# A change to a kernel

A Trainium2 kernel in raw Bass. Each change is traced through the code before it is run; then its result is given, and at the end why.

## The inputs

From the reference program:

~~~python
kernel_name = 'mk_seq_preln_d1_jaxref_r4_4a358e'
~~~

The reference program's inputs, by name, type and shape:

~~~text
L0_attn_x: float32 [32, 512, 256]
L0_attn_attn_norm_w: float32 [1, 256]
L0_attn_ffn_norm_w: float32 [1, 256]
L0_attn_Wq: float32 [1, 256, 256]
L0_attn_Wk: float32 [1, 256, 64]
L0_attn_Wv: float32 [1, 256, 64]
L0_attn_Wo: float32 [1, 256, 256]
L0_attn_Wg: float32 [1, 256, 688]
L0_attn_Wu: float32 [1, 256, 688]
L0_attn_Wd: float32 [1, 688, 256]
L0_attn_m_norm_w: float32 [3, 256]
L0_attn_Win: float32 [3, 256, 512]
L0_attn_conv_w: float32 [3, 256, 4]
L0_attn_conv_b: float32 [3, 256]
L0_attn_Wx: float32 [3, 256, 288]
L0_attn_A_log: float32 [3, 256, 16]
L0_attn_Dp: float32 [3, 256]
L0_attn_Wout: float32 [3, 256, 256]
L0_ffn_Wg: float32 [8, 256]
L0_ffn_ln_scale: float32 [8, 256]
L0_ffn_ln_bias: float32 [8, 256]
L0_ffn_W1: float32 [8, 256, 64]
L0_ffn_b1: float32 [8, 64]
L0_ffn_W2: float32 [8, 64, 256]
L0_ffn_b2: float32 [8, 256]
~~~

## The kernel

This version passes the check below. Parts that the changes do not touch are left out, as marked.

~~~python
from contextlib import ExitStack
import concourse.bass as bass
from concourse import mybir
F32 = mybir.dt.float32
BF16 = mybir.dt.bfloat16
ALU = mybir.AluOpType
ACT = mybir.ActivationFunctionType
AX = mybir.AxisListType
P = 128
EPS_RMS = 1e-6
EPS_LN = 1e-5
MASKED = -1e30
def layered_block_kernel(nc, x, attn_norm_w, ffn_norm_w, Wq, Wk, Wv, Wo, Wg, Wu, Wd, m_norm_w, Win, conv_w,
                         conv_b, Wx, A_log, Dp, Wout, gate_W, ln_scale, ln_bias, W1, b1, W2, b2, out):
    B, T, D = x.shape
    HF = D // P
    NC = T // P
    NH, HD = 16, D // 16
    NKV = Wk.shape[2] // HD
    NL = Win.shape[0]
    NS = A_log.shape[2]
    KC = conv_w.shape[2]
    FF = Wg.shape[2]
    FT = -(-FF // P)
    FR = FF - (FT - 1) * P
    NE, _, EH = W1.shape
    ET = NE * EH // P
    G = NS // 2
    SCALE = float(HD) ** -0.5
    PRODUCTS = [(0, 0), (0, 1), (1, 0), (1, 1), (0, 2), (2, 0)]
    KR = len(PRODUCTS) * HD
    ctx = ExitStack()
    with ctx:
        def sb(name, shape, dt=F32):
            return ctx.enter_context(nc.sbuf_tensor(name, shape, dt))
        sems = []
        def sem(name):
            s = ctx.enter_context(nc.semaphore(name))
            sems.append(s)
            return s
# ... lines 41 to 47 left out
        wo = sb("wo", [P, NKV, D])
# ... lines 49 to 74 left out
        res = sb("res", [P, HF, T])
        tA = sb("tA", [P, HF, T])
        tB = sb("tB", [P, HF, T])
        rs = sb("rs", [P, T])
        xbp = sb("xbp", [P, HF, KC - 1 + T])
        delta = xbp[:, :, KC - 1:KC - 1 + T]
        sz = sb("sz", [P, HF, T])
        xc = sb("xc", [P, HF, T])
# ... lines 83 to 86 left out
        cs = [sb(f"cs{k}", [P, 2, T]) for k in range(2)]
        hid = decay[0]
        x0t = cs[0]
        lg = sb("lg", [P, NC, NE])
        lmx = sb("lmx", [P, NC, 1])
        oh = sb("oh", [P, NC, NE])
        oht = sz[0:NE, 0, :]
        ohtb = sz[:, 1, :].bitcast(BF16)[0:NE, 0:T]
        hres = sb("hres", [P, HF, T])
        hA = sb("hA", [P, HF, T])
        xio = hA[:].rearrange("p h t -> p (h t)").rearrange("p (c d) -> p c d", c=NC)
        hxn = sb("hxn", [P, HF, T])
        x0h = hxn
        hrs = sb("hrs", [P, T])
# ... lines 101 to 105 left out
        vp = sb("vp", [P, NC, NKV, 2 * HD])
        prob = sb("prob", [P, 4 * (2 * T - P)])
        rest = prob[:, 0:3 * T].rearrange("p (h t) -> p h t", t=T)
        mx = sb("mx", [P, NC, NH])
        negm = parts[0:NH, 0, 0, :]
        qk_dram = nc.dram_tensor("qk_parts", [3, (HF + 1) * P, T], BF16).ap()
        x0_dram = nc.dram_tensor("x_by_feature", [B, P, HF * T], F32).ap()
        nm_dram = nc.dram_tensor("neg_max", [NH, T], BF16).ap()
        gb = prob[:, 0:FT * T].rearrange("p (m t) -> p m t", t=T)
        def prob_of(s):
            return prob[:, 4 * T:] if s % 2 else prob[:, 0:4 * T]
        def gate_tile(m):
            return gb[:, m, :]
        hb = ctx.enter_context(nc.psum_tensor("hb", [P, 3, T], F32))
        bb = ctx.enter_context(nc.psum_tensor("bb", [P, 2, T], F32))
        cbk = ctx.enter_context(nc.psum_tensor("cbk", [P, T], F32))
        yb = ctx.enter_context(nc.psum_tensor("yb", [P, 2, T], F32))
# ... lines 123 to 164 left out
            def _(sp):
                sp.wait_ge(s_zero, 1)
                for dst, src in loads:
                    with nc.allow_non_contiguous_dma(reason="small columns, once"):
                        sp.dma_start(dst, src).then_inc(s_load, 16)
# ... lines 170 to 172 left out
                def link(ins):
                    count[0] += 1
                    ins.then_inc(s_pool0, 1)
                    pool.wait_ge(s_pool0, count[0])
                def select(t, fill, cond, base, pattern, row):
                    link(pool.affine_select(out=t, in_=t, compare_op=cond, fill=fill, base=base,
                                            pattern=pattern, channel_multiplier=row))
# ... lines 180 to 191 left out
            def _(act):
                act.wait_ge(s_load, 16 * len(loads))
                act.activation(aneg[:], aneg[:], ACT.Exp).then_inc(s_ae, 1)
            @block.tensor
            def _(pe):
                pe.wait_ge(s_load, 16 * len(loads))
                for m in range(ET):
                    for h in range(HF):
                        last = pe.matmul(cbk[:, m * NE:(m + 1) * NE], w1[:, h, m * P:(m + 1) * P],
                                         lnb[:, h, :], start=(h == 0), stop=(h == HF - 1))
                last.then_inc(s_b1, 1)
# ... lines 203 to 205 left out
                def link(ins):
                    count[0] += 1
                    ins.then_inc(s_dve0, 1)
                    dve.wait_ge(s_dve0, count[0])
# ... lines 210 to 246 left out
        t_res = sem("t_res")
        t_sq = sem("t_sq")
        t_stat = sem("t_stat")
        t_ln = sem("t_ln")
        t_rs = sem("t_rs")
        t_cen = sem("t_cen")
        t_xn = sem("t_xn")
        t_xb = sem("t_xb")
        t_z = sem("t_z")
        t_xbp = sem("t_xbp")
        t_conv = sem("t_conv")
        t_xc = sem("t_xc")
        t_bc = sem("t_bc")
        t_dl = sem("t_dl")
        t_split = sem("t_split")
        t_abs = sem("t_abs")
        t_delta = sem("t_delta")
        t_u = sem("t_u")
        b_ready = sem("b_ready")
# ... lines 266 to 275 left out
        t_out = sem("t_out")
        e_x0 = sem("e_x0")
        e_lg = sem("e_lg")
# ... lines 279 to 293 left out
        h_cen = sem("h_cen")
        h_x0w = sem("h_x0w")
        h_sq = sem("h_sq")
        h_stat = sem("h_stat")
        h_ln = sem("h_ln")
        h_rs = sem("h_rs")
        h_xn = sem("h_xn")
        h_q = sem("h_q")
# ... lines 302 to 331 left out
        MAXB = [[(0, 0), (P, 2)], [(0, 3)], [(0, 1)]]
        EXPB = [[[0], [1], [2], [3]], [[0], [1], [2], [3]], [[0, 1], [2, 3]], [[0, 1, 2, 3]]]
        EXPN = [len(b) for b in EXPB]
        NB = 3
        def exp_unit(s):
            return sum(EXPN) * (s // NC) + sum(EXPN[0:s % NC])
        PL = 2 * G + 4
        POINTS = NL * PL + 10
        ATTEND = [(s, part) for s in range(NH) for part in range(2 if s % NC < 2 else 1)]
        HEAD = ([("load",), ("centre",), ("var",), ("scale",), ("ms",), ("norm",)]
                + [("q", j) for j in range(3)] + [("qk",), ("mid",), ("v",)]
                + [("max", h) for h in range(NH)] + [("maxrow",)]
                + [("attend", s, part) for s, part in ATTEND] + [("last",)]
                + [("wo", j) for j in range(HF)] + [("fms",), ("fnorm",)]
                + [("gate", m) for m in range(FT)] + [("silu",)] + [("up", m) for m in range(FT)]
                + [("down", m) for m in range(FT)])
        PLACE = [0, 1, 2, 3, 4, 5, 6, 7, 8, 9, 10, 11, 14, 15, 16, 17, 18, 19, 20, 21, 21, 22, 22, 23, 24, 25, 26, 27, 28, 30, 31, 32, 33, 34, 35, 36, 37, 38, 39, 40, 41, 42, 43, 44, 45, 46, 47, 48, 49, 50, 51, 52, 53, 54, 55, 56, 57, 58, 59, 60, 60, 61, 61, 62, 63, 64, 65, 66, 67, 68, 68, 68, 68, 69, 69, 69, 69]
        assert len(PLACE) == len(HEAD) and list(PLACE) == sorted(PLACE)
        BESIDE = [[w for w, p in zip(HEAD, PLACE) if p == point] for point in range(POINTS)]
        def scans(k):
            return k + 1 + k // G + 1
        def turn(head, tail):
            do_h, do_t = head is not None, tail is not None
            def beside(point, steps):
                if do_h:
                    for name, *which in BESIDE[point]:
                        if name in steps:
                            steps[name](*which)
# ... lines 360 to 392 left out
            def pe_program(pe):
                def project(dst, w, src, cols, n=P, stop=True):
                    for h in range(HF):
                        last = pe.matmul(dst, w[:, h, cols:cols + n], src[:, h, :], start=(h == 0),
                                         stop=(h == HF - 1))
                    return last
                def stat(dst, src):
                    for h in range(HF):
                        last = pe.matmul(dst, mean_w[:], src[:, h, :], start=(h == 0), stop=(h == HF - 1))
                    return last
                def both(w, src, ready, l, done):
                    for h in range(HF):
                        pe.wait_ge(ready, HF * l + h + 1)
                        for j in range(HF):
                            last = pe.matmul(bb[:, j, :], w[:, h, j * P:(j + 1) * P], src[:, h, :],
                                             start=(h == 0), stop=(h == HF - 1))
                            if h == HF - 1:
                                last.then_inc(done, 1)
                def pre(l):
                    wl = win[:, l]
                    for h in range(HF):
                        pe.wait_ge(t_sq, HF * l + h + 1)
                        last = pe.matmul(yb[:, 0, :], mean_w[:], tA[:, h, :], start=(h == 0), stop=(h == HF - 1))
                    last.then_inc(t_stat, 1)
                    beside(PL * l, steps)
                    both(wl, tB, t_xn, l, t_xb)
                    project(cbk[:], wl, tB, 2 * P)
                    project(yb[:, 1, :], wl, tB, 3 * P).then_inc(t_z, 1)
                def pre_x(l):
                    both(wxd[:, l], xc, t_xc, l, t_dl)
                    project(cbk[0:3 * 2 * NS, :], wxbc[:, l], xc, 0, 3 * 2 * NS).then_inc(t_bc, 1)
                def spread_b(l, g):
                    k = G * l + g
                    if g == 0:
                        pe.wait_ge(t_split, l + 1)
                        pe.wait_ge(t_delta, HF * (l + 1))
                    for j in range(2):
                        if g > 0:
                            pe.wait_ge(b_used, 2 * (k - 1) + j + 1)
                        pe.matmul(bb[:, j, :], selbc[:, 2 * g + j, :], bcs[:], start=True, stop=True
                                  ).then_inc(b_ready, 1)
                def spread_c(l, g, j):
                    n = 2 * g + j
                    if n > 0:
                        pe.wait_ge(c_copied, 2 * G * l + n)
                    pe.matmul(cbk[:], selbc[:, NS + n, :], bcs[:], start=True, stop=True).then_inc(c_ready, 1)
                def sum_states(l, g):
                    k = G * l + g
                    pe.wait_ge(weighed[0], k + 1)
                    pe.matmul(yb[:, 0, :], ident[:], state[k % 3][:, 0, 0, :], start=(g == 0), stop=(g == G - 1))
                    if g < G - 1:
                        pe.wait_ge(weighed[1], (G - 1) * l + g + 1)
                    else:
                        pe.wait_ge(weighed_last, l + 1)
                    for j in range(2):
                        last = pe.matmul(yb[:, 1, :], ident[:], state[k % 3][:, 1, j, :],
                                         start=(g == 0 and j == 0), stop=(g == G - 1 and j == 1))
                    last.then_inc(summed, 1)
                def post(l):
                    both(wout[:, l], tA, t_yg, l, t_out)
                def experts_norm():
                    pe.wait_ge(t_res, HF * (NL + 1) + 1)
                    stat(yb[:, 0, :], x0t).then_inc(t_stat, 1)
                    beside(PL * NL, steps)
                    pe.wait_ge(t_sq, HF * NL + 1)
                    stat(yb[:, 1, :], tA).then_inc(t_stat, 1)
                    beside(PL * NL + 1, steps)
                    pe.wait_ge(t_xn, HF * NL + 1)
                    for c in range(NC):
                        for h in range(HF):
                            last = pe.matmul(cbk[:, c * NE:(c + 1) * NE], tB[:, h, c * P:(c + 1) * P],
                                             gwt[:, h, :], start=(h == 0), stop=(h == HF - 1))
                    last.then_inc(e_lg, 1)
                    pe.wait_ge(t_sq, HF * NL + 2)
                    stat(yb[:, 0, :], tA).then_inc(t_stat, 1)
                def experts():
                    beside(PL * NL + 2, steps)
                    pe.wait_ge(e_oh, 1)
                    for c in range(NC):
                        last = pe.transpose(cbk[0:NE, c * P:(c + 1) * P], oh[:, c, :], ident[:])
                    last.then_inc(e_oht, 1)
                    beside(PL * NL + 3, steps)
                    pe.wait_ge(t_xn, HF * NL + 2)
                    for m in range(ET):
                        if m >= 2:
                            pe.wait_ge(e_gelu, m - 1)
                        project(bb[:, m % 2, :], w1, tB, m * P).then_inc(e_hp, 1)
                        if m == 0:
                            pe.wait_ge(e_ohc, 1)
                        if m >= 2:
                            pe.wait_ge(e_hm, m - 1)
                        pe.matmul(yb[:, m % 2, :], sele[:, m * P:(m + 1) * P], ohtb, start=True,
                                  stop=True).then_inc(e_mask, 1)
                        beside(PL * NL + 4 + m, steps)
                    beside(PL * NL + 8, steps)
                    pe.wait_ge(e_hm, ET)
                    for j in range(2):
                        for m in range(ET):
                            pe.matmul(bb[:, j, :], w2[:, m, j * P:(j + 1) * P],
                                      hid[:, m // 2, m % 2, :], start=(m == 0), stop=False)
                        last = pe.matmul(bb[:, j, :], b2r[:, j * P:(j + 1) * P], oht, start=False, stop=True)
                    last.then_inc(e_w2, 1)
                    beside(PL * NL + 9, steps)
                    pe.wait_ge(e_fin, 1)
                    for b in range(2):
                        for c in range(2):
                            for h in range(HF):
                                last = pe.transpose(yb[:, b, c * D + h * P:c * D + h * P + P],
                                                    tA[:, h, (2 * b + c) * P:(2 * b + c + 1) * P], ident[:])
                        last.then_inc(e_ft, 1)
                def h_load():
                    pe.wait_ge(h_x, 16)
                    for h in range(HF):
                        for c in range(NC):
                            last = pe.transpose(hb[:, h, c * P:(c + 1) * P], xio[:, c, h * P:(h + 1) * P],
                                                ident[:])
                    last.then_inc(h_tr, 1)
                def h_mean():
                    pe.wait_ge(h_x0, 1)
                    stat(hb[:, 2, :], x0h).then_inc(h_stat, 1)
                def h_norm(m, bank):
                    pe.wait_ge(h_sq, m)
                    stat(hb[:, bank, :], hxn).then_inc(h_stat, 1)
                def h_qk(j):
                    pe.wait_ge(h_xn, 1)
                    if j < HF:
                        project(hb[:, j, :], wq, hxn, j * P)
                    else:
                        project(hb[:, 2, :], wk, hxn, 0).then_inc(h_q, 1)
                def h_values():
                    pe.wait_ge(h_lo2, 1)
                    for c in range(NC):
                        for h in range(HF):
                            last = pe.matmul(hb[:, 0, c * 64:(c + 1) * 64], hxn[:, h, c * P:(c + 1) * P],
                                             wv[:, h, :], start=(h == 0), stop=(h == HF - 1))
                    last.then_inc(h_v, 1)
# ... lines 529 to 542 left out
                def h_maxrow():
                    pe.wait_ge(h_mx, NB * NH)
                    for c in range(NC):
                        last = pe.transpose(hb[0:NH, 0, c * P:(c + 1) * P], mx[:, c, :], ident[:])
                    last.then_inc(h_mt, 1)
# ... lines 548 to 564 left out
                def h_weigh(s):
                    a, c = divmod(s, NC)
                    n = T - c * P
                    pe.wait_ge(h_p, exp_unit(s + 1))
                    if c == 0 and a > 0:
                        pe.wait_ge(h_ot, a)
                    v = prob_of(s)
                    for j in range(4):
                        last = pe.matmul(hb[32 * j:32 * j + 32, 2, c * P:T], vp[:, c, a, :],
                                         v[:, j * n:(j + 1) * n], start=(c == 0), stop=(c == NC - 1))
                    last.then_inc(h_pv, 1)
                def h_attn_out(j):
                    pe.wait_ge(h_on, NKV)
                    for a in range(NKV):
                        last = pe.matmul(hb[:, j, :], wo[:, a, j * P:(j + 1) * P], of[:, a, :],
                                         start=(a == 0), stop=(a == NKV - 1))
                    last.then_inc(h_wo, 1)
                def h_ffn_gate(m):
                    n = P if m < FT - 1 else FR
                    if m == 0:
                        pe.wait_ge(h_xn, 2)
                    if m >= 3:
                        pe.wait_ge(h_gc, m - 2)
                    project(hb[0:n, m % 3, :], wg, hxn, m * P, n).then_inc(h_g, 1)
                def h_ffn_up(m):
                    n = P if m < FT - 1 else FR
                    pe.wait_ge(h_gc, FT - 2 + m if m < 3 else FT)
                    if m >= 3:
                        pe.wait_ge(h_h, m - 2)
                    project(hb[0:n, m % 3, :], wu, hxn, m * P, n).then_inc(h_u, 1)
                def h_ffn_down(m):
                    n = P if m < FT - 1 else FR
                    if m == 0:
                        pe.wait_ge(h_h, FT)
                    for j in range(HF):
                        last = pe.matmul(hb[:, j, :], wd[0:n, m, j * P:(j + 1) * P], gate_tile(m)[0:n],
                                         start=(m == 0), stop=(m == FT - 1))
                    if m == FT - 1:
                        last.then_inc(h_wd, 1)
                steps = {"load": h_load, "centre": h_mean, "var": lambda: h_norm(1, 0), "ms": lambda: h_norm(2, 1),
                         "q": h_qk, "v": h_values, "max": h_max, "maxrow": h_maxrow, "attend": h_attend,
                         "last": lambda: h_weigh(NH - 1), "wo": h_attn_out, "fms": lambda: h_norm(3, 2),
                         "gate": h_ffn_gate, "up": h_ffn_up, "down": h_ffn_down}
                if do_t:
                    for l in range(NL):
# ... lines 610 to 634 left out
            def act_program(act):
                def exp_and_log():
                    act.preload_act_table_set("natural_log_exp_and_others")
                def root(dst, src, eps, ln, rs_sem, n):
                    act.activation(dst, src, ACT.Ln, bias=epsc[:, eps:eps + 1]).then_inc(ln, 1)
                    act.wait_ge(ln, n)
                    act.activation(dst, dst, ACT.Exp, scale=-0.5).then_inc(rs_sem, 1)
                def pre(l):
                    for h in range(HF):
                        act.wait_ge(t_res, HF * l + h + 1)
                        act.activation(tA[:, h, :], res[:, h, :], ACT.Square).then_inc(t_sq, 1)
                    act.wait_ge(t_stat, l + 1)
                    root(rs[:], yb[:, 0, :], 0, t_ln, t_rs, l + 1)
                    beside(PL * l, steps)
                    for h in range(HF):
                        act.wait_ge(t_xb, HF * l + h + 1)
                        act.activation(xbp[:, h, KC - 1:KC - 1 + T], bb[:, h, :], ACT.Copy).then_inc(t_xbp, 1)
                    act.wait_ge(t_z, l + 1)
                    act.activation(sz[:, 0, :], cbk[:], ACT.Silu)
                    act.activation(sz[:, 1, :], yb[:, 1, :], ACT.Silu)
                    for h in range(HF):
                        act.wait_ge(t_conv, HF * l + h + 1)
                        act.activation(xc[:, h, :], tA[:, h, :], ACT.Silu).then_inc(t_xc, 1)
                    exp_and_log()
                def softplus(l):
                    for h in range(HF):
                        act.wait_ge(t_dl, HF * l + h + 1)
                        act.activation(tA[:, h, :], bb[:, h, :], ACT.Abs).then_inc(t_abs, 1)
                    for h in range(HF):
                        act.wait_ge(t_abs, 3 * HF * l + h + 1)
                        act.activation(tA[:, h, :], tA[:, h, :], ACT.Exp, scale=-1.0).then_inc(t_abs, 1)
                    for h in range(HF):
                        act.wait_ge(t_abs, 3 * HF * l + HF + h + 1)
                        act.activation(tA[:, h, :], tA[:, h, :], ACT.Ln, bias=epsc[:, 2:3]).then_inc(t_abs, 1)
                def decays(l, g, h):
                    k = G * l + g
                    if g == 0:
                        act.wait_ge(t_delta, HF * l + h + 1)
                    elif k >= 2:
                        act.wait_ge(scanned, scans(k - 2))
                    for j in range(2):
                        last = act.activation(decay[k % 2][:, h, j, 1:T], delta[:, h, 1:T], ACT.Exp,
                                              scale=aneg[:, l, h, 2 * g + j:2 * g + j + 1])
                    last.then_inc(decay_ready, 1)
                def copy_c(l, g, j):
                    k = G * l + g
                    if g >= 2:
                        act.wait_ge(weighed[0], k - 1)
                        act.wait_ge(weighed[1], (G - 1) * l + g - 1)
                    act.wait_ge(c_ready, 2 * k + j + 1)
                    act.activation(cs[k % 2][:, j, :], cbk[:], ACT.Copy).then_inc(c_copied, 1)
                def experts_norm():
                    beside(PL * NL, steps)
                    act.wait_ge(t_cen, 1)
                    act.activation(tA[:], tB[:], ACT.Square).then_inc(t_sq, 1)
                    act.wait_ge(t_stat, NL + 2)
                    root(rs[:], yb[:, 1, :], 1, t_ln, t_rs, NL + 1)
                    beside(PL * NL + 1, steps)
                    act.wait_ge(t_xn, HF * NL + 1)
                    act.activation(tA[:], tB[:], ACT.Square).then_inc(t_sq, 1)
                    act.wait_ge(t_stat, NL + 3)
                    root(rs[:], yb[:, 0, :], 1, t_ln, t_rs, NL + 2)
                def experts():
                    beside(PL * NL + 2, steps)
                    act.wait_ge(e_oht, 1)
                    act.activation(oht, cbk[0:NE, :], ACT.Copy)
                    act.activation(ohtb, cbk[0:NE, :], ACT.Copy).then_inc(e_ohc, 1)
                    beside(PL * NL + 3, steps)
                    for m in range(ET):
                        act.wait_ge(e_hp, m + 1)
                        act.activation(hid[:, m // 2, m % 2, :], bb[:, m % 2, :], ACT.Gelu,
                                       bias=b1c[:, m:m + 1]).then_inc(e_gelu, 1)
                        beside(PL * NL + 4 + m, steps)
                    exp_and_log()
                    beside(PL * NL + 8, steps)
                    beside(PL * NL + 9, steps)
                    fin = state[0][:].rearrange("p h n t -> p (h n t)")
                    for b in range(2):
                        act.wait_ge(e_ft, b + 1)
                        act.activation(fin[:, b * 2 * D:(b + 1) * 2 * D], yb[:, b, :], ACT.Copy
                                       ).then_inc(e_fc, 1)
                def h_load():
                    act.wait_ge(h_tr, 1)
                    act.activation(x0h[:], hb[:, 0:2, :], ACT.Copy).then_inc(h_x0, 1)
                def h_square(src):
                    act.wait_ge(h_x0w, 16)
                    act.activation(hxn[:], src, ACT.Square).then_inc(h_sq, 1)
                def h_root(m, bank, eps):
                    act.wait_ge(h_stat, m + 1)
                    root(hrs[:], hb[:, bank, :], eps, h_ln, h_rs, m)
                def h_var():
                    act.wait_ge(h_cen, 1)
                    h_square(hA[:])
                def h_ms():
                    act.wait_ge(h_cen, 2)
                    h_square(hres[:])
                def h_first():
                    act.wait_ge(h_q, 1)
                    act.activation(parts[:, 0], hb[:], ACT.Copy).then_inc(h_hi, 1)
                def h_mid_():
                    act.wait_ge(h_lo1, 1)
                    act.activation(parts[:, 1], rest, ACT.Copy).then_inc(h_mid, 1)
                def h_values():
                    act.wait_ge(h_v, 1)
                    act.activation(vp[:, :, :, 0:HD], hb[:, 0, 0:NC * 64].rearrange(
                        "p (c g j) -> p c g j", c=NC, g=NKV), ACT.Copy).then_inc(h_vp, 1)
                def h_negmax():
                    act.wait_ge(h_mt, 1)
                    act.activation(negm, hb[0:NH, 0, :], ACT.Copy, scale=-1.0).then_inc(h_nm, 1)
                def h_probs(s, part):
                    c = s % NC
# ... lines 746 to 758 left out
                def h_take(a):
                    act.wait_ge(h_pv, NC * (a + 1))
                    act.activation(of[:, a, :], hb[:, 2, :], ACT.Copy).then_inc(h_ot, 1)
                def h_inv(a):
                    act.wait_ge(h_rw, a + 1)
                    act.activation(hrs[:], hrs[:], ACT.Ln).then_inc(h_dl, 1)
                    act.wait_ge(h_dl, a + 1)
                    act.activation(hrs[:], hrs[:], ACT.Exp, scale=-1.0).then_inc(h_ri, 1)
                def h_last():
                    h_take(NKV - 1)
                    h_inv(NKV - 1)
                def h_fms():
                    act.wait_ge(h_r2, HF)
                    h_square(hres[:])
                def h_gate(m):
                    n = P if m < FT - 1 else FR
                    act.wait_ge(h_g, m + 1)
                    act.activation(gate_tile(m)[0:n], hb[0:n, m % 3, :], ACT.Copy).then_inc(h_gc, 1)
                def h_silu():
                    act.wait_ge(h_gc, FT)
                    act.activation(gb[:, 0:FT - 1], gb[:, 0:FT - 1], ACT.Silu)
                    act.activation(gb[0:FR, FT - 1], gb[0:FR, FT - 1], ACT.Silu).then_inc(h_si, 1)
                    exp_and_log()
                steps = {"load": h_load, "var": h_var, "scale": lambda: h_root(1, 0, 1), "ms": h_ms,
                         "norm": lambda: h_root(2, 1, 0), "qk": h_first, "mid": h_mid_, "v": h_values,
                         "maxrow": h_negmax, "attend": h_probs, "last": h_last, "fms": h_fms,
                         "fnorm": lambda: h_root(3, 2, 0), "gate": h_gate, "silu": h_silu}
                exp_and_log()
                if do_t:
                    for l in range(NL):
# ... lines 789 to 810 left out
            def dve_program(dve):
                own = [0]
                def link(ins):
                    own[0] += 1
                    ins.then_inc(t_own, 1)
                    dve.wait_ge(t_own, own[0])
                def over_halves(v, n=HF):
                    return v.rearrange("p (a t) -> p a t", a=1).broadcast_to([P, n, T])
                def take():
                    for h in range(HF):
                        dve.tensor_copy(res[:, h, :], hres[:, h, :]).then_inc(t_res, 1)
                def pre(l):
                    dve.wait_ge(t_rs, l + 1)
                    for h in range(HF):
                        dve.tensor_tensor(tB[:, h, :], res[:, h, :], rs[:], ALU.mult).then_inc(t_xn, 1)
                    beside(PL * l, steps)
                def conv(l):
                    for h in range(HF):
                        dve.wait_ge(t_xbp, HF * l + h + 1)
                        last = dve.tensor_scalar(tA[:, h, :], xbp[:, h, 0:T], cw[:, l, h, 0:1],
                                                 cb[:, l, h:h + 1], ALU.mult, ALU.add)
                        for k in range(1, KC):
                            link(last)
                            last = dve.scalar_tensor_tensor(out=tA[:, h, :], in0=xbp[:, h, k:k + T],
                                                            scalar=cw[:, l, h, k:k + 1], in1=tA[:, h, :],
                                                            op0=ALU.mult, op1=ALU.add)
                        last.then_inc(t_conv, 1)
                def split(l):
                    dve.wait_ge(t_bc, l + 1)
                    link(dve.tensor_copy(bcs[0:6 * NS, :], cbk[0:6 * NS, :]))
                    link(dve.tensor_tensor(bcr, cbk[0:4 * NS, :], bcs[0:4 * NS, :], ALU.subtract))
                    link(dve.tensor_copy(bcs[0:4 * NS, :], bcr))
                    dve.tensor_tensor(bcs[0:2 * NS, :], bcr[0:2 * NS, :], bcs[0:2 * NS, :],
                                      ALU.subtract).then_inc(t_split, 1)
                    for h in range(HF):
                        dve.wait_ge(t_abs, 3 * HF * l + 2 * HF + h + 1)
                        dve.scalar_tensor_tensor(out=delta[:, h, :], in0=bb[:, h, :], scalar=0.0,
                                                 in1=tA[:, h, :], op0=ALU.max, op1=ALU.add
                                                 ).then_inc(t_delta, 1)
                    for h in range(HF):
                        dve.wait_ge(t_delta, HF * l + h + 1)
                        dve.tensor_tensor(tB[:, h, :], delta[:, h, :], xc[:, h, :], ALU.mult
                                          ).then_inc(t_u, 1)
# ... lines 854 to 874 left out
                def enter(l, g):
                    k = G * l + g
                    if k >= 3:
                        dve.wait_ge(summed, k - 2)
                    for j in range(2):
                        dve.wait_ge(b_ready, 2 * k + j + 1)
                        dve.tensor_tensor(state[k % 3][:, :, j, :], tB[:], over_halves(bb[:, j, :]),
                                          ALU.mult).then_inc(b_used, 1)
                def scan(l, g):
                    k = G * l + g
                    dve.wait_ge(b_used, 2 * k + 2)
                    dve.wait_ge(decay_ready, HF * (k + 1))
                    flat = state[k % 3][:].rearrange("p h n t -> p (h n t)")
                    dve.tensor_tensor_scan(flat, decay[k % 2][:].rearrange("p h n t -> p (h n t)"), flat, 0.0,
                                           ALU.mult, ALU.add).then_inc(scanned, 1)
                def weigh_last(l):
                    k = G * l + G - 1
                    dve.wait_ge(scanned, scans(k))
                    dve.wait_ge(c_copied, 2 * k + 2)
                    v = state[k % 3][:, 1]
                    dve.tensor_tensor(v, v, cs[k % 2][:], ALU.mult).then_inc(weighed_last, 1)
                def post(l):
                    dve.wait_ge(summed, G * (l + 1))
                    beside(PL * l + 3 + 2 * G, steps)
                    for h in range(HF):
                        link(dve.scalar_tensor_tensor(out=tA[:, h, :], in0=xc[:, h, :],
                                                      scalar=dp[:, l, h:h + 1], in1=yb[:, h, :],
                                                      op0=ALU.mult, op1=ALU.add))
                        dve.tensor_tensor(tA[:, h, :], tA[:, h, :], sz[:, h, :], ALU.mult).then_inc(t_yg, 1)
                    for h in range(HF):
                        dve.wait_ge(t_out, HF * l + h + 1)
                        dve.tensor_tensor(res[:, h, :], res[:, h, :], bb[:, h, :], ALU.add).then_inc(t_res, 1)
                def experts_norm():
                    dve.wait_ge(e_x0, 16)
                    dve.wait_ge(t_res, HF * (NL + 1))
                    dve.tensor_tensor(x0t[:], x0t[:], res[:], ALU.add).then_inc(t_res, 1)
                    dve.wait_ge(t_stat, NL + 1)
                    dve.wait_ge(t_res, HF * (NL + 1) + 1)
                    dve.tensor_tensor(tB[:], x0t[:], over_halves(yb[:, 0, :]), ALU.subtract
                                      ).then_inc(t_cen, 1)
                    beside(PL * NL, steps)
                    dve.wait_ge(t_cen, 1)
                    dve.wait_ge(t_rs, NL + 1)
                    dve.tensor_tensor(tB[:], tB[:], over_halves(rs[:]), ALU.mult).then_inc(t_xn, 1)
                def experts_pick():
                    beside(PL * NL + 1, steps)
                    dve.wait_ge(e_lg, 1)
                    link(dve.tensor_copy(lg[:], cbk[:, 0:NC * NE].rearrange("p (c e) -> p c e", c=NC)))
                    link(dve.tensor_reduce(lmx[:], lg[:], AX.X, ALU.max))
                    link(dve.tensor_tensor(lg[:], lg[:], lmx[:].broadcast_to([P, NC, NE]), ALU.is_ge))
                    link(dve.tensor_tensor(lg[:], lg[:], rank_w[:], ALU.mult))
                    link(dve.tensor_reduce(lmx[:], lg[:], AX.X, ALU.max))
                    dve.tensor_tensor(oh[:], lg[:], lmx[:].broadcast_to([P, NC, NE]), ALU.is_equal
                                      ).then_inc(e_oh, 1)
                def experts():
                    beside(PL * NL + 2, steps)
                    dve.wait_ge(t_rs, NL + 2)
                    dve.tensor_tensor(tB[:], tB[:], over_halves(rs[:]), ALU.mult).then_inc(t_xn, 1)
                    beside(PL * NL + 3, steps)
                    for m in range(ET):
                        dve.wait_ge(e_gelu, m + 1)
                        dve.wait_ge(e_mask, m + 1)
                        v = hid[:, m // 2, m % 2, :]
                        dve.tensor_tensor(v, v, yb[:, m % 2, :], ALU.mult).then_inc(e_hm, 1)
                        beside(PL * NL + 4 + m, steps)
                    beside(PL * NL + 8, steps)
                    dve.wait_ge(e_w2, 1)
                    dve.tensor_tensor(tA[:], x0t[:], bb[:], ALU.add).then_inc(e_fin, 1)
                    beside(PL * NL + 9, steps)
                    dve.memset(hid[:, :, :, 0:1], 0.0)
                def h_centre():
                    dve.wait_ge(h_stat, 1)
                    dve.tensor_tensor(hA[:], x0h[:], over_halves(hb[:, 2, :]), ALU.subtract).then_inc(h_cen, 1)
                def h_scale():
                    dve.wait_ge(h_cen, 1)
                    dve.wait_ge(h_rs, 1)
                    dve.tensor_tensor(hres[:], hA[:], over_halves(hrs[:]), ALU.mult).then_inc(h_cen, 1)
                def h_norm():
                    dve.wait_ge(h_cen, 2)
                    dve.wait_ge(h_rs, 2)
                    dve.tensor_tensor(hxn[:], hres[:], over_halves(hrs[:]), ALU.mult).then_inc(h_xn, 1)
                def h_rest():
                    dve.wait_ge(h_hi, 1)
                    dve.tensor_tensor(rest, hb[:], parts[:, 0], ALU.subtract).then_inc(h_lo1, 1)
                def h_third():
                    dve.wait_ge(h_mid, 1)
                    dve.tensor_tensor(parts[:, 2], rest, parts[:, 1], ALU.subtract).then_inc(h_lo2, 1)
                def h_max(h):
                    for b in range(NB):
                        dve.wait_ge(h_s, NB * h + b + 1)
                        for col, c in MAXB[b]:
                            last = dve.tensor_reduce(mx[:, c, h:h + 1], hb[:, b, col:col + (c + 1) * P], AX.X,
                                                     ALU.max)
                        last.then_inc(h_mx, 1)
                def h_sums(a):
                    dve.wait_ge(h_ot, a + 1)
                    if a > 0:
                        dve.wait_ge(h_on, a)
                    dve.stream_shuffle(hrs[:], of[:, a, :], [HD + i % HD for i in range(32)]).then_inc(h_rw, 1)
                def h_normalise(a):
                    dve.wait_ge(h_ri, a + 1)
                    dve.tensor_tensor(of[:, a, :], of[:, a, :], hrs[:], ALU.mult).then_inc(h_on, 1)
                def h_attended(s, part):
                    if part:
                        return
                    if s % NC == 1 and s > NC:
                        h_sums(s // NC - 1)
                    if s % NC == 3 and s > NC:
                        h_normalise(s // NC - 1)
                def h_last():
                    h_sums(NKV - 1)
                    h_normalise(NKV - 1)
                def h_attn_out(j):
                    dve.wait_ge(h_wo, j + 1)
                    dve.tensor_tensor(hres[:, j, :], hres[:, j, :], hb[:, j, :], ALU.add).then_inc(h_r2, 1)
                def h_fnorm():
                    dve.wait_ge(h_rs, 3)
                    dve.wait_ge(h_r2, HF)
                    dve.tensor_tensor(hxn[:], hres[:], over_halves(hrs[:]), ALU.mult).then_inc(h_xn, 1)
                def h_up(m):
                    n = P if m < FT - 1 else FR
                    dve.wait_ge(h_si, 1)
                    dve.wait_ge(h_u, m + 1)
                    v = gate_tile(m)[0:n]
                    dve.tensor_tensor(v, v, hb[0:n, m % 3, :], ALU.mult).then_inc(h_h, 1)
                def h_down(m):
                    if m == FT - 1:
                        dve.wait_ge(h_wd, 1)
                        dve.tensor_tensor(hres[:], hres[:], hb[:, 0:2, :], ALU.add).then_inc(h_r2, 1)
# ... lines 1004 to 1032 left out
            def pool_program(pool):
                for l in range(NL):
                    for g in range(G):
# ... lines 1036 to 1043 left out
                        if g < G - 1:
                            if g == 0:
                                pool.wait_ge(scanned, scans(k))
                            v = state[k % 3][:, 1]
                            pool.tensor_tensor(v, v, cs[k % 2][:], ALU.mult).then_inc(weighed[1], 1)
            with nc.Block() as block:
                block.sync(sp_program)
# ... lines 1051 to 1054 left out
                    block.gpsimd(pool_program)
        turn_sems = sems[setup_sems:]
        def clear():
            for s in turn_sems:
                nc.sync.sem_clear(s)
            nc.all_engine_barrier()
        turn(0, None)
        clear()
# ... lines 1063 to 1067 left out
_INS = ["L0_attn_x", "L0_attn_attn_norm_w", "L0_attn_ffn_norm_w", "L0_attn_Wq", "L0_attn_Wk", "L0_attn_Wv",
# ... lines 1069 to 1071 left out
def kernel(**inputs):
# ... lines 1073 to 1078 left out
    for name in _INS:
        a = _np.ascontiguousarray(inputs[name])
        arrays[f"in_{name}_dram"] = a
        args.append(nc.dram_tensor(f"in_{name}_dram", a.shape, _mybir.dt.from_np(a.dtype), kind="ExternalInput").ap())
    shape = inputs["L0_attn_x"].shape
    args.append(nc.dram_tensor("out_0_dram", shape, _mybir.dt.float32, kind="ExternalOutput").ap())
# ... lines 1085 to 1088 left out
~~~

## The check

Each version is built for the chip and then run in the instruction-level simulator with its race detector on. The run must end, and the outputs must be finite and agree with the reference within bounds. A version can fail by a data race, a semaphore race, a deadlock, NaN or inf, wrong values, a read of memory that it has not written, or a refusal by the build. The simulator fills memory that was never written with NaN and refuses most reads of bytes that still belong to an earlier tile. The race detector takes semaphore waits and drains, with what follows from them, as order. Queue order serves between TensorE's matmuls and transposes, except in the row-tile case below; on another engine it does not order a compute instruction's write after an earlier compute instruction's read, whatever the distance. It also counts as data races, when nothing orders them, two engines on one PSUM bank and 32-partition quadrant, reads included; two matmuls from different row tiles of one tiling mode into one bank and quadrant; and two Pool instructions in which different Q7 cores both read or both write the same 16 partitions, the cores being counted from each operand's start partition. A wait on an engine's compute instruction covers its earlier compute instructions. Most reads of SBUF or PSUM bytes last written under another tensor's name are refused, padding included.

## Change 1, to the kernel above

~~~diff
--- before.py
+++ after.py
@@ -87,6 +87,7 @@
         cs = [sb(f"cs{k}", [P, 2, T]) for k in range(2)]
         hid = decay[0]
         x0t = cs[0]
+        ers = xc[:, 0, :]
         lg = sb("lg", [P, NC, NE])
         lmx = sb("lmx", [P, NC, 1])
         oh = sb("oh", [P, NC, NE])
@@ -106,6 +107,7 @@
         vp = sb("vp", [P, NC, NKV, 2 * HD])
         prob = sb("prob", [P, 4 * (2 * T - P)])
         rest = prob[:, 0:3 * T].rearrange("p (h t) -> p h t", t=T)
+        hms = prob[:, 0:T]
         mx = sb("mx", [P, NC, NH])
         negm = parts[0:NH, 0, 0, :]
         qk_dram = nc.dram_tensor("qk_parts", [3, (HF + 1) * P, T], BF16).ap()
@@ -254,11 +256,13 @@
         t_xb = sem("t_xb")
         t_z = sem("t_z")
         t_xbp = sem("t_xbp")
+        t_zs = sem("t_zs")
         t_conv = sem("t_conv")
         t_xc = sem("t_xc")
         t_bc = sem("t_bc")
         t_dl = sem("t_dl")
         t_split = sem("t_split")
+        t_vr = sem("t_vr")
         t_abs = sem("t_abs")
         t_delta = sem("t_delta")
         t_u = sem("t_u")
@@ -295,6 +299,7 @@
         h_x0w = sem("h_x0w")
         h_sq = sem("h_sq")
         h_stat = sem("h_stat")
+        h_vr = sem("h_vr")
         h_ln = sem("h_ln")
         h_rs = sem("h_rs")
         h_xn = sem("h_xn")
@@ -338,14 +343,14 @@
         PL = 2 * G + 4
         POINTS = NL * PL + 10
         ATTEND = [(s, part) for s in range(NH) for part in range(2 if s % NC < 2 else 1)]
-        HEAD = ([("load",), ("centre",), ("var",), ("scale",), ("ms",), ("norm",)]
+        HEAD = ([("load",), ("centre",), ("var",), ("scale",), ("norm",)]
                 + [("q", j) for j in range(3)] + [("qk",), ("mid",), ("v",)]
                 + [("max", h) for h in range(NH)] + [("maxrow",)]
                 + [("attend", s, part) for s, part in ATTEND] + [("last",)]
                 + [("wo", j) for j in range(HF)] + [("fms",), ("fnorm",)]
                 + [("gate", m) for m in range(FT)] + [("silu",)] + [("up", m) for m in range(FT)]
                 + [("down", m) for m in range(FT)])
-        PLACE = [0, 1, 2, 3, 4, 5, 6, 7, 8, 9, 10, 11, 14, 15, 16, 17, 18, 19, 20, 21, 21, 22, 22, 23, 24, 25, 26, 27, 28, 30, 31, 32, 33, 34, 35, 36, 37, 38, 39, 40, 41, 42, 43, 44, 45, 46, 47, 48, 49, 50, 51, 52, 53, 54, 55, 56, 57, 58, 59, 60, 60, 61, 61, 62, 63, 64, 65, 66, 67, 68, 68, 68, 68, 69, 69, 69, 69]
+        PLACE = [0, 1, 2, 3, 5, 6, 7, 8, 9, 10, 11, 14, 15, 16, 17, 18, 19, 20, 21, 21, 22, 22, 23, 24, 25, 26, 27, 28, 30, 31, 32, 33, 34, 35, 36, 37, 38, 39, 40, 41, 42, 43, 44, 45, 46, 47, 48, 49, 50, 51, 52, 53, 54, 55, 56, 57, 58, 59, 60, 60, 61, 61, 62, 63, 64, 65, 66, 67, 68, 68, 68, 68, 69, 69, 69, 69]
         assert len(PLACE) == len(HEAD) and list(PLACE) == sorted(PLACE)
         BESIDE = [[w for w, p in zip(HEAD, PLACE) if p == point] for point in range(POINTS)]
         def scans(k):
@@ -410,16 +415,17 @@
                                 last.then_inc(done, 1)
                 def pre(l):
                     wl = win[:, l]
+                    both(wl, res, t_res, l, t_xb)
                     for h in range(HF):
                         pe.wait_ge(t_sq, HF * l + h + 1)
                         last = pe.matmul(yb[:, 0, :], mean_w[:], tA[:, h, :], start=(h == 0), stop=(h == HF - 1))
                     last.then_inc(t_stat, 1)
                     beside(PL * l, steps)
-                    both(wl, tB, t_xn, l, t_xb)
-                    project(cbk[:], wl, tB, 2 * P)
-                    project(yb[:, 1, :], wl, tB, 3 * P).then_inc(t_z, 1)
+                    project(cbk[:], wl, res, 2 * P)
+                    project(yb[:, 1, :], wl, res, 3 * P).then_inc(t_z, 1)
                 def pre_x(l):
                     both(wxd[:, l], xc, t_xc, l, t_dl)
+                    pe.wait_ge(t_zs, l + 1)
                     project(cbk[0:3 * 2 * NS, :], wxbc[:, l], xc, 0, 3 * 2 * NS).then_inc(t_bc, 1)
                 def spread_b(l, g):
                     k = G * l + g
@@ -456,15 +462,13 @@
                     beside(PL * NL, steps)
                     pe.wait_ge(t_sq, HF * NL + 1)
                     stat(yb[:, 1, :], tA).then_inc(t_stat, 1)
-                    beside(PL * NL + 1, steps)
-                    pe.wait_ge(t_xn, HF * NL + 1)
+                    pe.wait_ge(t_cen, 1)
                     for c in range(NC):
                         for h in range(HF):
                             last = pe.matmul(cbk[:, c * NE:(c + 1) * NE], tB[:, h, c * P:(c + 1) * P],
                                              gwt[:, h, :], start=(h == 0), stop=(h == HF - 1))
                     last.then_inc(e_lg, 1)
-                    pe.wait_ge(t_sq, HF * NL + 2)
-                    stat(yb[:, 0, :], tA).then_inc(t_stat, 1)
+                    beside(PL * NL + 1, steps)
                 def experts():
                     beside(PL * NL + 2, steps)
                     pe.wait_ge(e_oh, 1)
@@ -472,7 +476,7 @@
                         last = pe.transpose(cbk[0:NE, c * P:(c + 1) * P], oh[:, c, :], ident[:])
                     last.then_inc(e_oht, 1)
                     beside(PL * NL + 3, steps)
-                    pe.wait_ge(t_xn, HF * NL + 2)
+                    pe.wait_ge(t_xn, 2)
                     for m in range(ET):
                         if m >= 2:
                             pe.wait_ge(e_gelu, m - 1)
@@ -601,9 +605,9 @@
                                          start=(m == 0), stop=(m == FT - 1))
                     if m == FT - 1:
                         last.then_inc(h_wd, 1)
-                steps = {"load": h_load, "centre": h_mean, "var": lambda: h_norm(1, 0), "ms": lambda: h_norm(2, 1),
+                steps = {"load": h_load, "centre": h_mean, "var": lambda: h_norm(1, 0),
                          "q": h_qk, "v": h_values, "max": h_max, "maxrow": h_maxrow, "attend": h_attend,
-                         "last": lambda: h_weigh(NH - 1), "wo": h_attn_out, "fms": lambda: h_norm(3, 2),
+                         "last": lambda: h_weigh(NH - 1), "wo": h_attn_out, "fms": lambda: h_norm(2, 2),
                          "gate": h_ffn_gate, "up": h_ffn_up, "down": h_ffn_down}
                 if do_t:
                     for l in range(NL):
@@ -647,14 +651,10 @@
                     root(rs[:], yb[:, 0, :], 0, t_ln, t_rs, l + 1)
                     beside(PL * l, steps)
                     for h in range(HF):
-                        act.wait_ge(t_xb, HF * l + h + 1)
-                        act.activation(xbp[:, h, KC - 1:KC - 1 + T], bb[:, h, :], ACT.Copy).then_inc(t_xbp, 1)
-                    act.wait_ge(t_z, l + 1)
-                    act.activation(sz[:, 0, :], cbk[:], ACT.Silu)
-                    act.activation(sz[:, 1, :], yb[:, 1, :], ACT.Silu)
-                    for h in range(HF):
                         act.wait_ge(t_conv, HF * l + h + 1)
                         act.activation(xc[:, h, :], tA[:, h, :], ACT.Silu).then_inc(t_xc, 1)
+                    act.wait_ge(t_zs, l + 1)
+                    act.activation(sz[:], sz[:], ACT.Silu)
                     exp_and_log()
                 def softplus(l):
                     for h in range(HF):
@@ -690,10 +690,8 @@
                     act.wait_ge(t_stat, NL + 2)
                     root(rs[:], yb[:, 1, :], 1, t_ln, t_rs, NL + 1)
                     beside(PL * NL + 1, steps)
-                    act.wait_ge(t_xn, HF * NL + 1)
-                    act.activation(tA[:], tB[:], ACT.Square).then_inc(t_sq, 1)
-                    act.wait_ge(t_stat, NL + 3)
-                    root(rs[:], yb[:, 0, :], 1, t_ln, t_rs, NL + 2)
+                    act.wait_ge(t_vr, 2)
+                    root(ers, ers, 1, t_ln, t_rs, NL + 2)
                 def experts():
                     beside(PL * NL + 2, steps)
                     act.wait_ge(e_oht, 1)
@@ -721,13 +719,13 @@
                     act.activation(hxn[:], src, ACT.Square).then_inc(h_sq, 1)
                 def h_root(m, bank, eps):
                     act.wait_ge(h_stat, m + 1)
-                    root(hrs[:], hb[:, bank, :], eps, h_ln, h_rs, m)
+                    root(hrs[:], hb[:, bank, :], eps, h_ln, h_rs, m if m == 1 else 3)
+                def h_root_ms():
+                    act.wait_ge(h_vr, 2)
+                    root(hms[:], hms[:], 0, h_ln, h_rs, 2)
                 def h_var():
                     act.wait_ge(h_cen, 1)
                     h_square(hA[:])
-                def h_ms():
-                    act.wait_ge(h_cen, 2)
-                    h_square(hres[:])
                 def h_first():
                     act.wait_ge(h_q, 1)
                     act.activation(parts[:, 0], hb[:], ACT.Copy).then_inc(h_hi, 1)
@@ -779,10 +777,9 @@
                     act.activation(gb[:, 0:FT - 1], gb[:, 0:FT - 1], ACT.Silu)
                     act.activation(gb[0:FR, FT - 1], gb[0:FR, FT - 1], ACT.Silu).then_inc(h_si, 1)
                     exp_and_log()
-                steps = {"load": h_load, "var": h_var, "scale": lambda: h_root(1, 0, 1), "ms": h_ms,
-                         "norm": lambda: h_root(2, 1, 0), "qk": h_first, "mid": h_mid_, "v": h_values,
+                steps = {"load": h_load, "var": h_var, "scale": lambda: h_root(1, 0, 1), "norm": h_root_ms, "qk": h_first, "mid": h_mid_, "v": h_values,
                          "maxrow": h_negmax, "attend": h_probs, "last": h_last, "fms": h_fms,
-                         "fnorm": lambda: h_root(3, 2, 0), "gate": h_gate, "silu": h_silu}
+                         "fnorm": lambda: h_root(2, 2, 0), "gate": h_gate, "silu": h_silu}
                 exp_and_log()
                 if do_t:
                     for l in range(NL):
@@ -822,8 +819,14 @@
                 def pre(l):
                     dve.wait_ge(t_rs, l + 1)
                     for h in range(HF):
-                        dve.tensor_tensor(tB[:, h, :], res[:, h, :], rs[:], ALU.mult).then_inc(t_xn, 1)
+                        dve.wait_ge(t_xb, HF * l + h + 1)
+                        dve.tensor_tensor(xbp[:, h, KC - 1:KC - 1 + T], bb[:, h, :], rs[:], ALU.mult
+                                          ).then_inc(t_xbp, 1)
                     beside(PL * l, steps)
+                def gates(l):
+                    dve.wait_ge(t_z, l + 1)
+                    dve.tensor_tensor(sz[:, 0, :], cbk[:], rs[:], ALU.mult)
+                    dve.tensor_tensor(sz[:, 1, :], yb[:, 1, :], rs[:], ALU.mult).then_inc(t_zs, 1)
                 def conv(l):
                     for h in range(HF):
                         dve.wait_ge(t_xbp, HF * l + h + 1)
@@ -835,6 +838,8 @@
                                                             scalar=cw[:, l, h, k:k + 1], in1=tA[:, h, :],
                                                             op0=ALU.mult, op1=ALU.add)
                         last.then_inc(t_conv, 1)
+                        if h == HF - 1:
+                            gates(l)
                 def split(l):
                     dve.wait_ge(t_bc, l + 1)
                     link(dve.tensor_copy(bcs[0:6 * NS, :], cbk[0:6 * NS, :]))
@@ -915,6 +920,10 @@
                     beside(PL * NL, steps)
                     dve.wait_ge(t_cen, 1)
                     dve.wait_ge(t_rs, NL + 1)
+                    dve.tensor_tensor(ers, rs[:], yb[:, 1, :], ALU.mult).then_inc(t_vr, 1)
+                    dve.wait_ge(t_vr, 1)
+                    dve.tensor_tensor(ers, ers, rs[:], ALU.mult).then_inc(t_vr, 1)
+                    dve.wait_ge(e_lg, 1)
                     dve.tensor_tensor(tB[:], tB[:], over_halves(rs[:]), ALU.mult).then_inc(t_xn, 1)
                 def experts_pick():
                     beside(PL * NL + 1, steps)
@@ -929,7 +938,8 @@
                 def experts():
                     beside(PL * NL + 2, steps)
                     dve.wait_ge(t_rs, NL + 2)
-                    dve.tensor_tensor(tB[:], tB[:], over_halves(rs[:]), ALU.mult).then_inc(t_xn, 1)
+                    dve.wait_ge(t_xn, 1)
+                    dve.tensor_tensor(tB[:], tB[:], over_halves(ers), ALU.mult).then_inc(t_xn, 1)
                     beside(PL * NL + 3, steps)
                     for m in range(ET):
                         dve.wait_ge(e_gelu, m + 1)
@@ -948,11 +958,14 @@
                 def h_scale():
                     dve.wait_ge(h_cen, 1)
                     dve.wait_ge(h_rs, 1)
+                    dve.tensor_tensor(hms[:], hrs[:], hb[:, 0, :], ALU.mult).then_inc(h_vr, 1)
+                    dve.wait_ge(h_vr, 1)
+                    dve.tensor_tensor(hms[:], hms[:], hrs[:], ALU.mult).then_inc(h_vr, 1)
                     dve.tensor_tensor(hres[:], hA[:], over_halves(hrs[:]), ALU.mult).then_inc(h_cen, 1)
                 def h_norm():
                     dve.wait_ge(h_cen, 2)
                     dve.wait_ge(h_rs, 2)
-                    dve.tensor_tensor(hxn[:], hres[:], over_halves(hrs[:]), ALU.mult).then_inc(h_xn, 1)
+                    dve.tensor_tensor(hxn[:], hres[:], over_halves(hms[:]), ALU.mult).then_inc(h_xn, 1)
                 def h_rest():
                     dve.wait_ge(h_hi, 1)
                     dve.tensor_tensor(rest, hb[:], parts[:, 0], ALU.subtract).then_inc(h_lo1, 1)
@@ -1055,8 +1068,9 @@
                     block.gpsimd(pool_program)
         turn_sems = sems[setup_sems:]
         def clear():
-            for s in turn_sems:
-                nc.sync.sem_clear(s)
+            engines = (nc.sync, nc.tensor, nc.scalar, nc.vector, nc.gpsimd)
+            for n, s in enumerate(turn_sems):
+                engines[n % len(engines)].sem_clear(s)
             nc.all_engine_barrier()
         turn(0, None)
         clear()
~~~

### Trace

1. Hunks in order.
 - `ers = xc[:, 0, :]` and `hms = prob[:, 0:T]`: new views of tensors `xc` and `prob`.
 - `t_zs`, `t_vr`, `h_vr`: new semaphores in the cleared range.
 - HEAD drops `("ms",)`, and PLACE drops its 4.
 - PE `pre`: `both(wl, res, t_res, l, t_xb)` comes first, before the statistic; it reads `res` and writes both `bb` banks. The gate projections read `res`.
 - PE `pre_x`: waits `t_zs` before `cbk`.
 - PE experts: logits use unscaled `tB` after `t_cen`; the second statistic goes, and `t_xn` is waited at 2.
 - PE/ACT head tables: fms becomes number 2.
 - ACT `pre`: the copy of `bb` goes; one in-place Silu on `sz` follows `t_zs`.
 - ACT: roots on `ers` and `hms`.
 - DVE: `xbp` is scaled from `bb`; `gates` writes `sz`; products are added for `ers` and `hms`.
 - `clear` spreads the clears over five engines.

2. Sizes. `bb` is `[P, 2, T]` and HF indexes its two halves, so HF = 2 and `bb[:, 0]`, `bb[:, 1]` are its two halves. PLACE ends at 69, so for that step to be issued POINTS = NL*PL + 10 must be at least 70. `bcs[0:6 * NS, :]` holds NS to 21, so G is at most 10 and PL at most 24. Hence NL is at least 3, and the layer loop has a trip l = 1.

3. PLACE and counts. One entry leaves each list, so the lengths still agree and the order stays sorted. Head `h_stat`: centre 1, var 2, fms 3; `h_root(2, 2, 0)` waits 3. `h_sq`: 1, then 2; `h_norm(2, 2)` waits 2. Roots use n = 1, 2, 3 for `h_ln` and `h_rs`, and `h_fnorm` waits `h_rs` 3. All meet.

4. `hms`. Could it be read unwritten, or overwritten early? DVE writes it from `hrs` and `hb[:, 0]`, waits `h_vr` 1, writes again; ACT waits 2 and takes the root in place; DVE `h_norm` waits `h_rs` 2. `rest` overlaps it, but `h_rest` waits `h_hi`, which follows `h_q`, then PE's `h_xn` wait, then the reader of `hms`. `hb[:, 0]` is rewritten by `h_qk(0)` only after `h_xn` 1, later on DVE than the read. Algebra: the mean of (hA*hrs)^2 is hrs^2 times the variance. Good.

5. Experts. `ers` sits on `xc`, whose PE reads lie behind the completed layers. `yb[:, 1]` is read by ACT's root, then by DVE after `t_rs` NL+1, so those two are ordered. `t_xn` now has only two increments and PE waits 2. DVE waits `e_lg` before overwriting `tB`, and `e_lg` comes from PE matmuls that need only `t_cen`, so there is no cycle. A positive per-token scale does not change the largest logit.

6. Gates. `gates(l)` waits `t_z`, reads `cbk` and `yb[:, 1]`, and its second product raises `t_zs`, which covers the first. ACT then applies Silu after its two `xc` activations. Does `post` see finished `sz`? Softplus's later `t_abs` increments cover the Silu, and `split` waits `t_abs`. PE's next write of `cbk` waits `t_zs`. Closed.

7. `bb` between `pre` and `pre_x`. `pre_x` waits `t_xc`, which follows `t_conv`; both `xbp` products precede `conv` on DVE, and their completion is covered. Closed.

8. `bb` between `post(l-1)` and the moved `both` in `pre(l)`. Is every reader of the previous contents finished before PE writes? The removed form waited `t_xn`, which followed `t_rs`, `t_stat`, both `t_sq`, and so both `t_res` increments. The new form waits only on `t_res`, one half at a time.
 DVE readers in `post`: `dve.wait_ge(t_out, HF * l + h + 1)`, then `dve.tensor_tensor(res[:, h, :], res[:, h, :], bb[:, h, :], ALU.add).then_inc(t_res, 1)`.
 Counts: `take` brings `t_res` to 2; `post(0)` h = 0 makes 3, h = 1 makes 4.
 PE in `pre(1)`: h = 0 waits `pe.wait_ge(ready, HF * l + h + 1)` = 3, so only the add on `bb[:, 0]` is known done. The inner loop then issues j = 0 into `bb[:, 0]`, which is safe, and j = 1 into `bb[:, 1]` with `start=True`.
 The h = 1 add, which reads `bb[:, 1]` and makes `t_res` 4, may not have run. The wait for 4 comes only at h = 1, after that matmul has been issued.

9. Does anything else order that pair? PE's own queue orders its matmuls, not DVE's read. `t_out` runs from PE to DVE. DVE's h = 1 add is behind its h = 0 add and `t_out` 2; nothing makes PE wait for it. The head steps' printed waits are on `h_` semaphores, and in the turn without a head they are absent altogether. The PE layer sequence calling `post` then `pre` is left out; the printed `pre(l)` must follow `post(l-1)` because it consumes that residual, and no guess is made at any further wait.

10. What follows. The Trainium skill's PSUM page says TensorE writing and VectorE reading one bank and quadrant at once is a collision that hardware does not arbitrate. Here the matmul covers 128 partitions of the bank being read, and the timing is close: the h = 0 add's completion releases PE just as DVE goes on to the h = 1 add. The same holds at each l >= 1. Trip l = 0 is safe: any earlier use of `bb` is in an earlier turn, before the barrier, and `take` reads `hres`.

11. `clear`. Clears move to several engines, after the blocks and before `nc.all_engine_barrier()`. Sync alone could clear every semaphore only if all engines had finished their waits at the block's end; whether each other engine is held there too rests on the block's exit, which is not printed, so no fault is shown.

12. Weighing. The counts, aliases and algebra close. The `bb[:, 1]` overwrite against DVE's residual add is unordered on any schedule with l >= 1, and it is also one PSUM bank with two engines. Wrong values could follow, but the unordered access is met first. The forecast is a data race.

Verdict before the run: it fails with a data race (chance of passing: 5 in 100).

### Result

The version failed with a data race.

~~~text
PsumBankConflict: PSUM bank conflict (core 0): DVE READ(bb) and the earlier PE WRITE(bb) both use PSUM bank 4, partitions 0-31, and nothing orders them: the earlier instruction is PE instruction #556 and engine DVE is only synchronized with PE instructions through #554.
Prior Instruction I-1573 :  PE Matmult out=[dt.float32@bb_set+512:[[1024, 128], [1, 512]]] in=[dt.float32@res_set:[[1024, 128], [1, 512]], dt.float32@win_set+1152:[[3072, 128], [1, 128]]] start_tensor_calc=True stop_tensor_calc=False tile_size=(128, 128) tile_position=(0, 0) 
Current Instruction I-3098 : DVE TensorTensor wait:S[t_out]>=2 out=[dt.float32@res_set+512:[[1024, 128], [1, 512]]] in=[dt.float32@res_set+512:[[1024, 128], [1, 512]], dt.float32@bb_set+512:[[1024, 128], [1, 512]]] op=AluOpType.add  update:S[t_res]++1
~~~

## Trying a fix

Step 8 found it. PE #556 (I-1573) is the start=True matmul from `res[:, 0]` into `bb[:, 1]`, bank 4; DVE's I-3098, waiting `t_out` >= 2, reads that bank, ordered only through PE #554. A repair must hold PE until both residual adds finish.

~~~diff
--- before.py
+++ after.py
@@ -416,4 +416,5 @@
                 def pre(l):
                     wl = win[:, l]
+                    pe.wait_ge(t_res, HF * (l + 1))
                     both(wl, res, t_res, l, t_xb)
                     for h in range(HF):
~~~

For l = 1 the new wait is for 4, which only the h = 1 add brings, so both reads of `bb` precede both overwrites. `take` supplies 2 for l = 0. The adds need only `t_out`, raised earlier on PE, so no cycle appears. The other two calls of `both` follow DVE increments that cover the readers. What remains is a hidden fault in the spread `clear` or the left-out lines; the printed chains of `sz`, `ers` and `hms` close. Chance of passing: 86 in 100.

The patched version passed the check.

The run confirms that the wait for both residual adds removes the race, and that no second fault stood behind it in the simulator; the patched version was not run on a chip. It cures the fault with slightly more order than needed: the `h` = 0, `j` = 0 matmul into `bb[:, 0, :]` also waits for the `h` = 1 add, and that overlap is given up. `both` still precedes the statistic. That `take` runs before `pre(0)`, and the order of the calls on each engine, stand in left-out lines, so the try's argument on the counts and against a cycle rests partly on them.

## Why change 1 failed

The rule that decides the case, from the message and the check, is that two engines on one PSUM bank and quadrant must be ordered, reads included. The Trainium skill's PSUM page says the same of the hardware.

In the kernel before the change, `t_xn` protected these lines, since it followed both `t_sq` and so both `t_res` increments.

A chip could be harmed (not run): overlap raises `PSUM_COLLISION` and spoils reads, and an earlier write replaces the projection that the add needs.

The trace in hindsight. The forecast was right. Step 8 decided it; the message's pair is that matmul and that add, so it also settles step 9's doubt about a further wait.

Step 5 is false in "need only `t_cen`": PE's queue also passes `pe.wait_ge(t_sq, HF * NL + 1)` before those matmuls, count 7 with HF = 2 and NL = 3. That increment itself follows `t_cen`, so there is still no cycle. Step 1 miscounts in "the second statistic goes": of the three `stat` calls in PE's `experts_norm` the third goes, the one that made `t_stat` NL + 3.

Step 9's "turn without a head" and step 10's account of earlier `bb` uses rest on left-out lines. Step 6 takes the order of Silu and softplus partly from them too. Step 11's doubt about `clear` closes in the simulator only: the patched version keeps those clears.

To carry over. When a projection is moved ahead of the statistic that used to delay it, and now waits per half on a residual semaphore, check that each PSUM bank its first inner loop overwrites has its own reader ordered before the overwrite, by that count or by another wait; a count that covers only the operand half being read does not show this.
